# A change to a kernel

A Trainium2 kernel in raw Bass. Each change is traced through the code before it is run; then its result is given, and at the end why.

## The inputs

From the reference program:

~~~python
kernel_name = 'mk_vit_tower_d1_tok_img768_r4_b78b77'
~~~

The reference program's inputs, by name, type and shape:

~~~text
x: float32 [64, 12, 224, 224]
L0_tok_channel_weights: float32 [12, 192]
L0_attn_Wqkv_w: float32 [192, 576]
L0_attn_Wqkv_b: float32 [576]
L0_attn_sel_w: float32 [192, 2]
L0_attn_sel_b: float32 [2]
L0_attn_out_w: float32 [192, 192]
L0_attn_out_b: float32 [192]
L0_attn_temperature: float32 [1]
L0_ffn_in_weight: float32 [768, 192]
L0_ffn_in_bias: float32 [768]
L0_ffn_out_weight: float32 [768, 192]
~~~

## The kernel

This version passes the check below. Parts that the changes do not touch are left out, as marked.

~~~python
import numpy as np
import concourse.bass as bass
from concourse import mybir
from contextlib import ExitStack
B, C, IMG, PATCH, D, HEADS, HID = 64, 12, 224, 16, 192, 12, 768
N = IMG // PATCH
T = N * N
HD = D // HEADS
KSEL = int(np.ceil(np.sqrt(T)))
GB = 4
LAST = 5
NG = B // GB
BC = GB * C
SLOTS = GB * KSEL
HALF = T // 2
# ... lines 16 to 23 left out
TMC = 2 * BC + GB * AUX
FC = PR + TMC
W1 = C + 1
PAIRS = 8
PART_OF = [0, 0, 0, 1, 1, 1, 2, 2]
WPART_OF = [0, 1, 2, 0, 1, 2, 0, 1]
SK = PAIRS * W1
DH = D // 2
HP = HEADS // 2
ROWS = 2 * SLOTS
HT = HID // 128
FT = 7
FP = T // FT
OT = GB * FP
QR = 4
QB = QR * IMG
NQ = GB * C * IMG // QR // 128
TQ = 3
# ... lines 42 to 48 stand in the diff
_at = 0
for _name, _n in [("ident", 128), ("same", BC), ("bm2", SLOTS), ("bmzy", SLOTS), ("e4", SLOTS), ("bmt", GB),
                  ("r1", 1), ("iota14", KSEL), ("iota", T), ("tpos", 2), ("e13", 1), ("mh", 1),
                  ("mm", 1), ("ml", 1), ("bsel", GB), ("ones", T), ("f0", T)]:
    COLS[_name] = (_at, _at + _n)
    _at += _n
NCOLS = _at
def constants():
    k = np.zeros((128, NCOLS), np.float32)
    def col(name):
        a, b = COLS[name]
        return k[:, a:b]
    col("ident")[:] = np.eye(128)
    for b in range(GB):
        z, p = slice(b * C, b * C + C), slice(PR + b * C, PR + b * C + C)
        s = slice(b * KSEL, b * KSEL + KSEL)
        col("same")[z, z] = 1
        col("bm2")[z, s] = 1
# ... lines 67 to 78 left out
    for n in range(PAIRS):
        col("e13")[n * W1 + C] = 1
# ... lines 81 to 84 left out
class Steps:
    def __init__(self, sem, names):
        self.sem, self.names = sem, names.split()
    def at(self, group, name):
        return group * len(self.names) + (self.names.index(name) + 1)
def program(nc, x, cw, wqkv, bqkv, selw, selb, ow, ob, temp, w1t, b1, w2, consts, e48, e13r, out):
# ... lines 91 to 93 left out
    og = out.rearrange("(g b) (t i) e -> g (b t) (i e)", b=GB, i=FT)
    scratch = nc.dram_tensor("patch_sums", (NG, 128, NQ * N), f32, kind="Internal").ap()
    sums_in = scratch.rearrange("g p q -> g (p q)").rearrange("g (r q) -> g r q", r=BC)
    with ExitStack() as ctx:
# ... lines 98 to 101 left out
        def sem(name):
            return ctx.enter_context(nc.semaphore(name))
        K = sb("K", [128, NCOLS])
        def kc(name, rows=128):
            a, b = COLS[name]
            return K[0:rows, a:b]
# ... lines 108 to 113 left out
        W2 = sb("W2", [128, HT, D])
# ... lines 115 to 124 left out
        R = sb("R", [128, 2, NQ * N])
# ... lines 126 to 130 left out
        sc = {n: sb(n, [HALF, 2 * GB]) for n in ("var", "lr", "L", "t1", "t2", "s2", "al", "den", "rden", "kw", "ky")}
# ... lines 132 to 136 left out
        m8a, m8b = sb("m8a", [GB, 8]), sb("m8b", [GB, 8])
# ... lines 138 to 140 left out
        ST = [sb(f"ST{i}", [SLOTS, GB, T]) for i in range(4)]
        F = [sb(f"F{i}", [HALF, 2, FC]) for i in range(2)]
        v26, d1, d2 = (sb(n, [HALF, 4 * GB, W1]) for n in ("v26", "d1", "d2"))
# ... lines 144 to 146 left out
        act_sb = [sb(f"act{i}", [128, HT, GT]) for i in range(2)]
# ... lines 148 to 162 left out
        res, h1, xh = (sb(n, [SLOTS, D]) for n in ("res", "h1", "xh"))
        bst, mv = sb("bst", [SLOTS, 6]), sb("mv", [SLOTS, 2])
        XH = sb("XH", [DH + 1, 2, SLOTS])
        actS = sb("actS", [128, HT, SLOTS])
        OS = [sb(f"OS{i}", [SLOTS, D]) for i in range(2)]
        obuf = [sb(f"obuf{i}", [OT, FT, D]) for i in range(2)]
        psF, psA, psC = ps("psF"), ps("psA"), ps("psC")
        psO = [ps("psO0"), ps("psO1")]
        psS = ctx.enter_context(nc.psum_tensor("psS", [128, 3, 512], f32))
        w_in, w_zero = sem("weights_loaded"), sem("weights_zeroed")
        x_in = [sem(f"x_loaded{k}") for k in range(NX)]
        sums_out = [sem(f"sums_stored{k}") for k in range(2)]
        sums_back = [sem(f"sums_loaded{k}") for k in range(2)]
        y_out = [sem(f"out_stored{k}") for k in range(2)]
        passed = sem("waits_passed")
        tiles = [f"x{k}" for k in range(XT)]
        pool_L = Steps(sem("pool_halved_x"), " ".join(tiles))
        dve_L = Steps(sem("dve_summed_x"), " ".join(tiles))
        pool_P = Steps(sem("pool_token_sums"), "q01 q23 p")
        pe_A = Steps(sem("pe_tokens"), "tm zt sl st")
        dve_A = Steps(sem("dve_tokens"), "cp pr var ve z lr L D1 D0 t1 t2 s2 s3 den rden sel m8a mr1 m8b fx mr2 mk cs sr S S2 kp ST")
        act_A = Steps(sem("act_tokens"), "e fm")
        dve_R = Steps(sem("dve_rsqrt"), "h g " + " ".join(f"{n}{k}" for k in range(3) for n in "aby"))
        dve_K = Steps(sem("dve_stacks"), "al ky kw y w one mean d1 d2")
        act_K = Steps(sem("act_stacks"), "H M L k1 k2")
        pe_K = Steps(sem("pe_stacks"), "tr1 tr2")
        pe_G = Steps(sem("pe_queries"), "ga u rs")
        act_G = Steps(sem("act_queries"), "rs")
        dve_G = Steps(sem("dve_queries"), "zy rm dm ds ub0 ub1")
        pe_S = Steps(sem("pe_attention"), "sc et g gt at")
        dve_S = Steps(sem("dve_attention"), "sm mx nm ri gn g0 g1 h1 bs ba vr")
        act_S = Steps(sem("act_attention"), "e0 e1 e2 e3 e4 e5 t0 t1 t2")
        pe_C = Steps(sem("pe_chosen_ffn"), "xt f1 f2")
        dve_C = Steps(sem("dve_chosen_ffn"), "xh os")
        act_C = Steps(sem("act_chosen_ffn"), "XH ge")
        ffn = [f"n{k}" for k in range(2 * HT)]
        outs = [f"o{k}" for k in range(FT)]
        pe_F1 = Steps(sem("pe_ffn1"), " ".join(ffn))
        act_F1 = Steps(sem("act_gelu"), " ".join(ffn))
        pe_F2 = Steps(sem("pe_ffn2"), " ".join(outs))
        act_F2 = Steps(sem("act_out"), " ".join(outs))
        pe_W = Steps(sem("pe_weights"), "wt ws c sel q k v a4 b2 m1")
        splits = "h r1 ah m r2 am l al"
        dve_W = Steps(sem("dve_weights"), "wr0 ws0 wt0 ini idb mr mr2 wcr bw0 bw1 ms ms2 wcs rf wt ws cf cf2 raw sd sd2 s1 s0 tp tz tmm tmd tmb q k v a4 b2 ob m1 "
# ... lines 207 to 218 left out
        def active(p, lag):
            return not isinstance(p, int) or 0 <= p - lag < NG
        def exists(group):
            return not isinstance(group, int) or group >= 0
        def follows(group):
            return not isinstance(group, int) or group < NG
        def landed(group, par):
            return (group - par) * 8 + 16
        def tile_of(ap, i):
            return ap.rearrange("p (m i) -> p i m", i=FT)[:, i, :]
        @block.sync
        def _(sp):
# ... lines 231 to 235 left out
            sp.dma_start(K[:, :], consts).then_inc(w_in, 16)
            sp.wait_ge(dve_W.sem, dve_W.at(0, "wt0"))
            n = 1
            for b in range(GB):
                sp.dma_start(WR[b * C:b * C + C, :], cw).then_inc(w_in, 16)
                sp.dma_start(WR[PR + b * C:PR + b * C + C, :], cw).then_inc(w_in, 16)
                n += 2
            for k in range(PAIRS):
                sp.dma_start(WS[k * W1:k * W1 + C, :], cw).then_inc(w_in, 16)
                n += 1
            load_x(0, 0, 2)
            for dst, src in [
# ... lines 248 to 251 left out
                    (W2[:, :, :], w2.rearrange("(h p) e -> p h e", h=HT)),
# ... lines 253 to 259 left out
            def body(p, u, q):
                for k in range(XT):
                    if k == 3 and active(p, 1):
                        sp.wait_ge(dve_L.sem, dve_L.at(p - 1, f"x{XT - 1}"))
                        sp.dma_start(scratch[bass.ds(p - 1, 1)].rearrange("o p q -> (o p) q"),
                                     R[:, (u - 1) % 2, :]).then_inc(sums_out[(u - 1) % 2], 16)
                    if k == 5 and active(p, 1):
# ... lines 267 to 272 left out
                    if active(p, 0) and (k >= NX or not isinstance(p, int) or p):
# ... lines 274 to 280 left out
        def _(pool):
            def body(p, u, q):
                for k in range(XT):
                    if active(p, 0):
# ... lines 285 to 287 left out
                        if k == 5 and active(p, 1):
                            pool.wait_ge(pool_P.sem, pool_P.at(p - 1, "p"))
                        pool.tensor_tensor(v[:, :, 0:2, :], v[:, :, 0:2, :], v[:, :, 2:4, :], ALU.add).then_inc(pool_L.sem, 1)
                    if k == 4 and active(p, 0):
                        pool.wait_ge(pool_L.sem, pool_L.at(p, f"x{k}"))
                    if k == 4 and active(p, 1):
                        sum_quarters(p - 1, (u - 1) % 2)
            def sum_quarters(g, r):
# ... lines 296 to 301 left out
                if exists(g - 2):
                    pool.wait_ge(pe_A.sem, pe_A.at(g - 2, "tm"))
# ... lines 304 to 307 left out
        def _(pe):
# ... lines 309 to 352 left out
            def step_A(g, u, name):
                r = u % 2
                if name == "tm":
                    pe.wait_ge(pool_P.sem, pool_P.at(g, "p"))
                    if exists(g - 2):
                        pe.wait_ge(act_K.sem, act_K.at(g - 2, "k2"))
# ... lines 359 to 361 left out
                elif name == "zt":
# ... lines 363 to 366 left out
                elif name == "sl":
                    pe.wait_ge(dve_A.sem, dve_A.at(g, "sel"))
                    pe.wait_ge(act_A.sem, act_A.at(g, "fm"))
                    for k in range(2):
                        mm = pe.transpose(psA[0:GB, k * HALF:(k + 1) * HALF], TS[:, k, 1:1 + GB], kc("ident")[0:HALF, 0:HALF])
                else:
                    pe.wait_ge(dve_A.sem, dve_A.at(g, "sr"))
# ... lines 374 to 378 left out
            def step_K(g, u, name):
                k = int(name[2]) - 1
                pe.wait_ge(act_K.sem, act_K.at(g, "k1" if k else "L"))
                if not k and follows(g + 1):
                    pe.wait_ge(dve_A.sem, dve_A.at(g + 1, "ST"))
                to = psA[:, :].bitcast(bf16)
                for n in range(2 * GB):
                    c0 = (n % GB) * T + (n // GB) * HALF
                    mm = pe.transpose(to[0:SK, c0:c0 + HALF], SP[:, 2 * n + k, :, :].rearrange("p n c -> p (n c)"),
                                      identb[0:HALF, 0:HALF])
                mm.then_inc(pe_K.sem, 1)
            def step_G(g, u, name):
                r = u % 2
                if name == "ga":
                    pe.wait_ge(dve_A.sem, dve_A.at(g, "S2"))
                    if exists(g - 1):
                        pe.wait_ge(dve_S.sem, dve_S.at(g - 1, "h1"))
                    for k in range(2):
                        pe.matmul(psS[0:FR, 0, 0:SLOTS], F[r][:, k, 0:FR], Sg[:, k, 0, :], start=(k == 0), stop=(k == 1))
                    for k in range(2):
                        mm = pe.matmul(psS[0:ROWS, 0, ZR:ZR + 1 + GB], Sg[:, k, :, :].rearrange("p d s -> p (d s)"),
                                       TS[:, k, :], start=(k == 0), stop=(k == 1))
                else:
                    pe.wait_ge(dve_G.sem, dve_G.at(g, "zy"))
                    by_itself(pe)
                    for h in range(HEADS):
                        mm = pe.matmul(psS[0:ZR, 1 + h // HP, (h % HP) * SLOTS:(h % HP + 1) * SLOTS], A4[:, h, :],
                                       ZY[0:ZR, :], start=True, stop=True)
                    mm.then_inc(pe_G.sem, 1)
                    pe.wait_ge(dve_G.sem, dve_G.at(g, "dm"))
                    mm = pe.matmul(psS[0:SLOTS, 0, D:2 * D], ZY[:, :], BW[:, :], start=True, stop=True)
                mm.then_inc(pe_G.sem, 1)
            def step_S(g, u, name):
                r = u % 2
                if name == "sc":
                    pe.wait_ge(act_A.sem, act_A.at(g, "fm"))
                    pe.wait_ge(dve_G.sem, dve_G.at(g, "ub1"))
                    pe.wait_ge(act_G.sem, act_G.at(g, "rs"))
# ... lines 417 to 419 left out
                elif name == "et":
# ... lines 421 to 425 left out
                elif name == "g":
                    pe.wait_ge(act_S.sem, act_S.at(g, "t2"))
# ... lines 428 to 431 left out
                elif name == "gt":
# ... lines 433 to 442 left out
            def step_C(g, u, name):
                if name == "xt":
                    pe.wait_ge(dve_C.sem, dve_C.at(g, "xh"))
                    by_itself(pe)
                    for k in range(2):
                        mm = pe.transpose(psC[0:DH, k * SLOTS:(k + 1) * SLOTS], xh[:, k * DH:(k + 1) * DH],
                                          kc("ident")[0:SLOTS, 0:SLOTS])
                elif name == "f1":
                    pe.wait_ge(act_C.sem, act_C.at(g, "XH"))
                    for h in range(HT):
                        for k in range(2):
                            rows = slice(0, DH + 1) if k == 0 else slice(0, DH)
                            mm = pe.matmul(psC[:, h * SLOTS:(h + 1) * SLOTS], W1T[rows, k, h * 128:(h + 1) * 128],
                                           XH[rows, k, :], start=(k == 0), stop=(k == 1))
                else:
                    pe.wait_ge(act_C.sem, act_C.at(g, "ge"))
                    for h in range(HT):
                        mm = pe.matmul(psC[0:SLOTS, 0:D], actS[:, h, :], W2[:, h, :], start=(h == 0), stop=(h == HT - 1))
                mm.then_inc(pe_C.sem, 1)
            def step_F1(g, u, n):
                if n == 0:
                    pe.wait_ge(act_K.sem, act_K.at(g, "k1"))
                if exists(g if n else g - 1):
                    pe.wait_ge(act_F1.sem, act_F1.at(g if n else g - 1, f"n{(n - 1) % (2 * HT)}"))
                pe.matmul(psF[:, 0:GT // 2], M1S[:, (n // 2) * 128:(n // 2 + 1) * 128],
                          Stk1[u % 2][:, (n % 2) * (GT // 2):(n % 2 + 1) * (GT // 2)], start=True, stop=True).then_inc(pe_F1.sem, 1)
            def step_F2(g, u, n):
                i, m = n // 8, n % 8
                to = psO[(i + u) % 2][0:OT, 0:D]
                if m == 0:
                    if i == 0:
                        pe.wait_ge(act_F1.sem, act_F1.at(g, f"n{2 * HT - 1}"))
                    if exists(g if i >= 2 else g - 1):
                        pe.wait_ge(act_F2.sem, act_F2.at(g if i >= 2 else g - 1, f"o{(i - 2) % FT}"))
                if m < HT:
                    pe.matmul(to, tile_of(act_sb[u % 2][:, m, :], i), W2[:, m, :], start=(m == 0), stop=False)
                elif m == HT:
                    if i == 0:
                        pe.wait_ge(act_K.sem, act_K.at(g, "k2"))
                    pe.matmul(to, tile_of(Stk2[u][:, :], i), RS[:, :], start=False, stop=False)
                else:
                    if i == 0:
# ... lines 485 to 516 stand in the diff
            periods(nc.tensor, body, 6)
        @block.scalar
        def _(act):
            def step_A(g, u, name):
                if name == "e":
                    act.wait_ge(dve_A.sem, dve_A.at(g, "D0"))
                    act.activation(Ex2[:, :, :], Dm[:, :, :], ACT.Exp).then_inc(act_A.sem, 1)
                else:
                    act.wait_ge(pe_A.sem, pe_A.at(g, "zt"))
                    if exists(g - 2):
                        act.wait_ge(pe_S.sem, pe_S.at(g - 2, "sc"))
                    act.activation(FM[u % 2][:, :], psA[0:ZR, 0:T], ACT.Copy).then_inc(act_A.sem, 1)
            def step_K(g, u, name):
                if name in "HML":
                    act.wait_ge(dve_K.sem, dve_K.at(g, {"H": "mean", "M": "d1", "L": "d2"}[name]))
                    if name == "H" and exists(g - 1):
                        act.wait_ge(pe_K.sem, pe_K.at(g - 1, "tr2"))
                    src, n0, n1 = {"H": (v26, 0, 3), "M": (d1, 3, 6), "L": (d2, 6, 8)}[name]
                    act.activation(SP[:, :, n0:n1, :], src[:, :, :].unsqueeze(2).broadcast_to([HALF, 4 * GB, n1 - n0, W1]),
                                   ACT.Copy).then_inc(act_K.sem, 1)
                elif name == "k1":
                    act.wait_ge(pe_K.sem, pe_K.at(g, "tr1"))
                    if exists(g - 2):
                        act.wait_ge(pe_F1.sem, pe_F1.at(g - 2, f"n{2 * HT - 1}"))
                    act.activation(Stk1[u % 2][:, :], psA[:, :].bitcast(bf16)[0:SK, 0:GT], ACT.Copy).then_inc(act_K.sem, 1)
                else:
                    act.wait_ge(pe_K.sem, pe_K.at(g, "tr2"))
                    act.activation(Stk2[u][:, :], psA[:, :].bitcast(bf16)[0:SK, 0:GT], ACT.Copy).then_inc(act_K.sem, 1)
            def step_G(g, u, name):
                act.wait_ge(pe_G.sem, pe_G.at(g, "rs"))
                act.activation(res[:, :], psS[0:SLOTS, 0, D:2 * D], ACT.Copy).then_inc(act_G.sem, 1)
            def step_S(g, u, name):
                if name == "exp":
                    act.wait_ge(dve_S.sem, dve_S.at(g, "nm"))
                    for j in range(HP):
                        act.activation(Sm[:, j, :], Sm[:, j, :], ACT.Exp, bias=nm[:, j:j + 1],
                                       accum_out=rsum[:, j:j + 1]).then_inc(act_S.sem, 1)
                else:
                    act.wait_ge(pe_S.sem, pe_S.at(g, "et"))
                    if exists(g - 1):
                        act.wait_ge(pe_S.sem, pe_S.at(g - 1, "g"))
                    for n in range(3):
                        act.activation(ET[:, 4 * n:4 * n + 4, :], psS[0:HALF, n, 0:4 * ROWS]
                                       .rearrange("p (k s) -> p k s", k=4), ACT.Copy).then_inc(act_S.sem, 1)
            def step_C(g, u, name):
                if name == "XH":
                    act.wait_ge(pe_C.sem, pe_C.at(g, "xt"))
                    act.activation(XH[0:DH, :, :], psC[0:DH, 0:2 * SLOTS].rearrange("p (k s) -> p k s", k=2),
                                   ACT.Copy).then_inc(act_C.sem, 1)
                else:
                    act.wait_ge(pe_C.sem, pe_C.at(g, "f1"))
                    act.activation(actS[:, :, :], psC[:, 0:HT * SLOTS].rearrange("p (h s) -> p h s", h=HT),
                                   ACT.Gelu).then_inc(act_C.sem, 1)
            def step_F1(g, u, n):
                act.wait_ge(pe_F1.sem, pe_F1.at(g, f"n{n}"))
                act.activation(act_sb[u % 2][:, n // 2, (n % 2) * (GT // 2):(n % 2 + 1) * (GT // 2)],
                               psF[:, 0:GT // 2], ACT.Gelu).then_inc(act_F1.sem, 1)
            def step_F2(g, u, i):
                act.wait_ge(pe_F2.sem, pe_F2.at(g, f"o{i}"))
                if i == 3:
                    if exists(g - 1):
                        act.wait_ge(y_out[(u - 1) % 2], landed(g - 1, (u - 1) % 2))
                act.activation(obuf[u % 2][:, i, :], psO[(i + u) % 2][0:OT, 0:D], ACT.Copy).then_inc(act_F2.sem, 1)
                if i == FT - 1:
# ... lines 581 to 610 stand in the diff
            def weights_zeroed():
                dve.memset(WR[:, :], 0.0).then_inc(dve_W.sem, 1)
                dve.memset(WS[:, :], 0.0).then_inc(dve_W.sem, 1)
                dve.memset(XH[:, :, :], 1.0).then_inc(dve_W.sem, 1)
            def weights_first():
                dve.wait_ge(w_in, NW_IN * 16)
                for t in P:
                    dve.tensor_copy(t[:, :], kc("f0", PF))
                for t in F:
                    dve.memset(t[:, :, 0:Z1], 0.0)
                    dve.memset(t[:, :, Z1 + 1:PR], 0.0)
                    dve.memset(t[:, :, Z1:Z1 + 1], 1.0)
                dve.memset(rx[:, :], 1.0)
                dve.memset(sl1[:, :], -7.0)
                dve.tensor_copy(TS[:, :, 0], kc("tpos", HALF))
                dve.memset(m8b[:, :], -7.0).then_inc(dve_W.sem, 1)
                dve.tensor_copy(identb[:, :], kc("ident")).then_inc(dve_W.sem, 1)
                dve.tensor_reduce(mean_r[:, :], WR[:, :], AX.X, ALU.add).then_inc(dve_W.sem, 1)
                dve.wait_ge(dve_W.sem, dve_W.at(0, "mr"))
                dve.tensor_scalar(mean_r[:, :], mean_r[:, :], 1.0 / D, None, ALU.mult).then_inc(dve_W.sem, 1)
                dve.wait_ge(dve_W.sem, dve_W.at(0, "mr2"))
# ... lines 632 to 650 left out
                dve.wait_ge(pe_W.sem, pe_W.at(0, "sel"))
# ... lines 652 to 668 left out
            def weights_heads():
                banks = [(psS[:, 0], psS[:, 1]), (psS[:, 2], psA[:, :]), (psC[:, :], psO[1][:, :])]
                for m, (name, to) in enumerate([("q", MqT), ("k", MkT), ("v", MvT)]):
                    dve.wait_ge(pe_W.sem, pe_W.at(0, name))
                    for k in range(2):
                        ins = dve.tensor_copy(to[:, k * HP:(k + 1) * HP, :],
                                              banks[m][k][0:HD, 0:HP * ZR].rearrange("p (h c) -> p h c", h=HP))
                    ins.then_inc(dve_W.sem, 1)
                dve.wait_ge(pe_W.sem, pe_W.at(0, "a4"))
                for k in range(2):
                    ins = dve.tensor_scalar(A4[:, k * HP:(k + 1) * HP, :], (psA, psC)[k][0:ZR, 0:HP * ZR]
                                            .rearrange("p (h c) -> p h c", h=HP), float(HD) ** -0.5, None, ALU.mult)
                ins.then_inc(dve_W.sem, 1)
                dve.wait_ge(pe_W.sem, pe_W.at(0, "b2"))
                dve.tensor_copy(B2[:, :, :].rearrange("p (k j) e -> p k (j e)", k=3), psS[:, :, 0:2 * D]).then_inc(dve_W.sem, 1)
                dve.wait_ge(dve_W.sem, dve_W.at(0, "b2"))
                dve.scalar_tensor_tensor(out=B2[0:ZR, 0, :], in0=OB[:, :], scalar=kc("f0", ZR)[:, 0:1], in1=B2[0:ZR, 0, :],
                                         op0=ALU.mult, op1=ALU.add).then_inc(dve_W.sem, 1)
            def weights_ffn():
# ... lines 688 to 692 left out
                for t, f, to, n in (("M", M1f, M1S, HID), ("R", WS, RS, D)):
                    part, rest = M1h[:, 0:n], M1r[:, 0:n]
                    dve.tensor_copy(part, f[:, :]).then_inc(dve_W.sem, 1)
                    dve.wait_ge(dve_W.sem, dve_W.at(0, "h" + t))
                    dve.tensor_tensor(rest, f[:, :], part, ALU.subtract).then_inc(dve_W.sem, 1)
                    dve.tensor_scalar(to[:, :], part, kc("mh", SK), None, ALU.mult).then_inc(dve_W.sem, 1)
                    dve.wait_ge(dve_W.sem, dve_W.at(0, "ah" + t))
                    dve.tensor_copy(part, rest).then_inc(dve_W.sem, 1)
                    dve.wait_ge(dve_W.sem, dve_W.at(0, "m" + t))
                    dve.tensor_tensor(rest, rest, part, ALU.subtract).then_inc(dve_W.sem, 1)
                    dve.scalar_tensor_tensor(out=to[:, :], in0=part, scalar=kc("mm", SK), in1=to[:, :],
                                               op0=ALU.mult, op1=ALU.add).then_inc(dve_W.sem, 1)
                    dve.wait_ge(dve_W.sem, dve_W.at(0, "am" + t))
                    dve.tensor_copy(part, rest).then_inc(dve_W.sem, 1)
                    dve.wait_ge(dve_W.sem, dve_W.at(0, "l" + t))
                    dve.scalar_tensor_tensor(out=to[:, :], in0=part, scalar=kc("ml", SK), in1=to[:, :],
                                               op0=ALU.mult, op1=ALU.add).then_inc(dve_W.sem, 1)
                    dve.wait_ge(dve_W.sem, dve_W.at(0, "al" + t))
            def sum_tile(g, u, k):
                dve.wait_ge(pool_L.sem, pool_L.at(g, f"x{k}"))
                if k == 0:
                    if exists(g - 2):
                        dve.wait_ge(sums_out[u % 2], landed(g - 2, u % 2))
                v = X[:, (XT * u + k) % NX, :].rearrange("p (q r j l) -> p q j r l", q=TQ, r=QR, j=N)
                dve.tensor_reduce(R[:, u % 2, k * TQ * N:(k + 1) * TQ * N].rearrange("p (q j) -> p q j", q=TQ),
                                  v[:, :, :, 0:2, :], AX.XY, ALU.add).then_inc(dve_L.sem, 1)
            def rsqrt(p):
                g = p - 2
                if active(p, 2):
                    dve.wait_ge(dve_A.sem, dve_A.at(g, "ve"))
                elif active(p, 3):
                    dve.wait_ge(dve_A.sem, dve_A.at(g - 1, "s3"))
                if active(p, 4):
                    dve.wait_ge(dve_S.sem, dve_S.at(g - 2, "vr"))
                dve.tensor_scalar(rh[:, :], rx[:, :], -0.5, None, ALU.mult).then_inc(dve_R.sem, 1)
                dve.tensor_scalar(ry[:, :].bitcast(i32), rx[:, :].bitcast(i32), -0.5, float(0x5F3759DF),
                                  ALU.mult, ALU.add).then_inc(dve_R.sem, 1)
                for k in range(3):
                    dve.wait_ge(dve_R.sem, dve_R.at(g, f"y{k - 1}" if k else "g"))
                    dve.tensor_tensor(ra[:, :], ry[:, :], ry[:, :], ALU.mult).then_inc(dve_R.sem, 1)
                    dve.wait_ge(dve_R.sem, dve_R.at(g, f"a{k}"))
                    dve.tensor_tensor(rb[:, :], ra[:, :], rh[:, :], ALU.mult).then_inc(dve_R.sem, 1)
                    dve.wait_ge(dve_R.sem, dve_R.at(g, f"b{k}"))
                    dve.scalar_tensor_tensor(out=ry[:, :], in0=rb[:, :], scalar=1.5, in1=ry[:, :],
                                             op0=ALU.add, op1=ALU.mult).then_inc(dve_R.sem, 1)
                dve.wait_ge(dve_R.sem, dve_R.at(g, "y2"))
            def kb(t):
                return t.rearrange("p (k b) -> p k b", k=2)
            def by_c(t):
                return kb(t).unsqueeze(3).broadcast_to([HALF, 2, GB, C])
# ... lines 743 to 746 left out
            def stage_A(g, u, part):
                f = F[u % 2]
                p, aux = features(u)
                if part == "var":
                    dve.wait_ge(pe_A.sem, pe_A.at(g, "tm"))
# ... lines 752 to 754 left out
                    dve.wait_ge(dve_A.sem, dve_A.at(g, "cp"))
                    dve.tensor_tensor(prod[:, :, :], f[:, :, PR:FR], f[:, :, FR:FR + BC], ALU.mult).then_inc(dve_A.sem, 1)
                    dve.wait_ge(dve_A.sem, dve_A.at(g, "pr"))
                    dve.tensor_reduce(sc["var"][:, :], prod[:, :, :].rearrange("p k (b c) -> p (k b) c", c=C), AX.X, ALU.add).then_inc(dve_A.sem, 1)
                    dve.wait_ge(dve_A.sem, dve_A.at(g, "var"))
                    dve.tensor_scalar(rx[:, NORM1], sc["var"][:, :], EPS, None, ALU.add).then_inc(dve_A.sem, 1)
                elif part == "z":
                    dve.tensor_tensor(f[:, :, 0:BC].rearrange("p k (b c) -> p k b c", b=GB), p, by_c(ry[:, NORM1]), ALU.mult).then_inc(dve_A.sem, 1)
                    dve.tensor_tensor(kb(sc["lr"][:, :]), kb(ry[:, NORM1]), aux[:, :, :, 1], ALU.mult).then_inc(dve_A.sem, 1)
                    dve.wait_ge(dve_A.sem, dve_A.at(g, "lr"))
                    dve.tensor_tensor(kb(sc["L"][:, :]), kb(sc["lr"][:, :]), aux[:, :, :, 2], ALU.add).then_inc(dve_A.sem, 1)
                    dve.wait_ge(dve_A.sem, dve_A.at(g, "L"))
                    dve.tensor_scalar(Dm[:, 1, :], sc["L"][:, :], 0.0, None, ALU.min).then_inc(dve_A.sem, 1)
                    dve.tensor_scalar(Dm[:, 0, :], sc["L"][:, :], -1.0, 0.0, ALU.mult, ALU.min).then_inc(dve_A.sem, 1)
                elif part == "var2":
                    dve.tensor_scalar(sc["t1"][:, :], ry[:, NORM1], 1.0, None, ALU.add).then_inc(dve_A.sem, 1)
                    dve.wait_ge(dve_A.sem, dve_A.at(g, "t1"))
                    dve.tensor_tensor(sc["t2"][:, :], sc["t1"][:, :], sc["t1"][:, :], ALU.mult).then_inc(dve_A.sem, 1)
                    dve.wait_ge(dve_A.sem, dve_A.at(g, "t2"))
                    dve.tensor_tensor(sc["s2"][:, :], sc["t2"][:, :], sc["var"][:, :], ALU.mult).then_inc(dve_A.sem, 1)
                    dve.wait_ge(dve_A.sem, dve_A.at(g, "s2"))
                    dve.tensor_scalar(rx[:, NORM2], sc["s2"][:, :], EPS, None, ALU.add).then_inc(dve_A.sem, 1)
                elif part == "sel":
                    dve.wait_ge(act_A.sem, act_A.at(g, "e"))
                    dve.tensor_tensor(sc["den"][:, :], Ex2[:, 0, :], Ex2[:, 1, :], ALU.add).then_inc(dve_A.sem, 1)
                    dve.wait_ge(dve_A.sem, dve_A.at(g, "den"))
                    dve.reciprocal(sc["rden"][:, :], sc["den"][:, :]).then_inc(dve_A.sem, 1)
                    dve.wait_ge(dve_A.sem, dve_A.at(g, "rden"))
                    dve.tensor_tensor(TS[:, :, 1:1 + GB], kb(Ex2[:, 1, :]), kb(sc["rden"][:, :]), ALU.mult).then_inc(dve_A.sem, 1)
                elif part == "top":
                    dve.wait_ge(pe_A.sem, pe_A.at(g, "sl"))
                    by_itself(dve)
                    dve.max(m8a[:, :], psA[0:GB, 0:T]).then_inc(dve_A.sem, 1)
                    dve.wait_ge(dve_A.sem, dve_A.at(g, "m8a"))
                    by_itself(dve)
                    dve.match_replace(sl1[:, 0:T], m8a[:, :], psA[0:GB, 0:T], -1.0).then_inc(dve_A.sem, 1)
                    dve.wait_ge(dve_A.sem, dve_A.at(g, "mr1"))
                    by_itself(dve)
                    dve.max(m8b[:, :], sl1[:, :]).then_inc(dve_A.sem, 1)
                    dve.wait_ge(dve_A.sem, dve_A.at(g, "m8b"))
                    dve.memset(m8b[:, KSEL - 8:8], -7.0).then_inc(dve_A.sem, 1)
                    dve.wait_ge(dve_A.sem, dve_A.at(g, "fx"))
                    by_itself(dve)
                    dve.match_replace(sl2[:, :], m8b[:, :], sl1[:, :], -1.0).then_inc(dve_A.sem, 1)
                    dve.wait_ge(dve_A.sem, dve_A.at(g, "mr2"))
                    dve.tensor_scalar(mask[:, :], sl2[:, 0:T], 0.0, None, ALU.is_lt).then_inc(dve_A.sem, 1)
                    dve.wait_ge(dve_A.sem, dve_A.at(g, "mk"))
                    dve.tensor_tensor_scan(cum[:, :], kc("ones", GB), mask[:, :], 0.0, ALU.mult, ALU.add).then_inc(dve_A.sem, 1)
                    dve.wait_ge(dve_A.sem, dve_A.at(g, "cs"))
                    dve.tensor_tensor(srow[:, :], cum[:, :], mask[:, :], ALU.mult).then_inc(dve_A.sem, 1)
                else:
                    dve.wait_ge(pe_A.sem, pe_A.at(g, "st"))
# ... lines 807 to 813 left out
                    dve.scalar_tensor_tensor(out=ST[u][:, :, :], in0=psA[0:SLOTS, 0:T].unsqueeze(1).broadcast_to([SLOTS, GB, T]),
                                             scalar=kc("r1", SLOTS), in1=kc("bmt", SLOTS).unsqueeze(2).broadcast_to([SLOTS, GB, T]),
                                             op0=ALU.is_equal, op1=ALU.mult).then_inc(dve_A.sem, 1)
            def stage_K(g, u, part):
                if part == "v":
                    p, aux = features(u)
                    dve.tensor_tensor(sc["al"][:, :], sc["t1"][:, :], ry[:, NORM2], ALU.mult).then_inc(dve_K.sem, 1)
                    dve.tensor_tensor(sc["ky"][:, :], sc["t1"][:, :], keep[:, :], ALU.mult).then_inc(dve_K.sem, 1)
                    dve.wait_ge(dve_K.sem, dve_K.at(g, "al"))
                    dve.tensor_tensor(sc["kw"][:, :], sc["al"][:, :], keep[:, :], ALU.mult).then_inc(dve_K.sem, 1)
                    v = v26[:, :, :].rearrange("p (k b s) c -> p s k b c", k=2, b=GB)
                    dve.wait_ge(dve_K.sem, dve_K.at(g, "ky"))
                    dve.tensor_tensor(v[:, 1, :, :, 0:C], p, by_c(sc["ky"][:, :]), ALU.mult).then_inc(dve_K.sem, 1)
                    dve.wait_ge(dve_K.sem, dve_K.at(g, "kw"))
                    dve.tensor_tensor(v[:, 0, :, :, 0:C], p, by_c(sc["kw"][:, :]), ALU.mult).then_inc(dve_K.sem, 1)
                    dve.tensor_copy(v[:, 0, :, :, C], kb(keep[:, :])).then_inc(dve_K.sem, 1)
                    dve.tensor_tensor(v[:, 1, :, :, C], aux[:, :, :, 0], kb(keep[:, :]), ALU.mult).then_inc(dve_K.sem, 1)
                elif part == "d1":
                    dve.wait_ge(act_K.sem, act_K.at(g, "H"))
                    dve.tensor_tensor(d1[:, :, :], v26[:, :, :], SP[:, :, 0, :], ALU.subtract).then_inc(dve_K.sem, 1)
                else:
                    dve.wait_ge(act_K.sem, act_K.at(g, "M"))
                    dve.tensor_tensor(d2[:, :, :], d1[:, :, :], SP[:, :, 3, :], ALU.subtract).then_inc(dve_K.sem, 1)
            def stage_G(g, u, part):
                if part == "ga":
                    dve.wait_ge(pe_G.sem, pe_G.at(g, "ga"))
# ... lines 840 to 849 left out
            def stage_S(g, u, part):
                if part == "sc":
                    dve.wait_ge(pe_S.sem, pe_S.at(g, "sc"))
# ... lines 853 to 860 left out
                elif part == "g":
# ... lines 862 to 867 left out
                elif part == "gt":
                    dve.wait_ge(pe_S.sem, pe_S.at(g, "gt"))
# ... lines 870 to 872 left out
                                          kc("bm2", ZR).unsqueeze(1).unsqueeze(1).broadcast_to([ZR, 2, 3, SLOTS]), ALU.mult).then_inc(dve_S.sem, 1)
                else:
                    dve.wait_ge(pe_S.sem, pe_S.at(g, "at"))
                    dve.wait_ge(act_G.sem, act_G.at(g, "rs"))
                    if exists(g - 1):
                        dve.wait_ge(dve_C.sem, dve_C.at(g - 1, "os"))
                    dve.scalar_tensor_tensor(out=h1[:, :], in0=psS[0:SLOTS, 0, 0:D], scalar=dsel[:, 0:1], in1=res[:, :],
                                             op0=ALU.mult, op1=ALU.add).then_inc(dve_S.sem, 1)
                    dve.wait_ge(dve_S.sem, dve_S.at(g, "h1"))
                    dve.bn_stats(bst[:, :], h1[:, :]).then_inc(dve_S.sem, 1)
                    dve.wait_ge(dve_S.sem, dve_S.at(g, "bs"))
                    by_itself(dve)
                    dve.bn_aggr(mv[:, :], bst[:, :]).then_inc(dve_S.sem, 1)
                    dve.wait_ge(dve_S.sem, dve_S.at(g, "ba"))
                    dve.tensor_scalar(rx[0:SLOTS, NORMC], mv[:, 1:2], EPS, None, ALU.add).then_inc(dve_S.sem, 1)
            def stage_C(g, u, part):
                if part == "xh":
                    dve.tensor_scalar(xh[:, :], h1[:, :], mv[:, 0:1], ry[0:SLOTS, NORMC], ALU.subtract, ALU.mult).then_inc(dve_C.sem, 1)
# ... lines 891 to 921 stand in the diff
           L0_attn_out_b, L0_attn_temperature, L0_ffn_in_weight, L0_ffn_in_bias, L0_ffn_out_weight):
    import concourse.bacc as bacc
    from concourse.bass_utils import run_bass_kernel_spmd as run
    e48, e13r = np.zeros((1, FR), np.float32), np.zeros((1, SK), np.float32)
    e48[0, Z1] = 1
    e13r[0, C::W1] = 1
    arrays = {
        "x": x, "cw": L0_tok_channel_weights, "wqkv": L0_attn_Wqkv_w, "bqkv": np.reshape(L0_attn_Wqkv_b, (1, -1)),
        "selw": L0_attn_sel_w, "selb": np.reshape(L0_attn_sel_b, (1, -1)), "ow": L0_attn_out_w,
        "ob": np.reshape(L0_attn_out_b, (1, -1)), "temp": np.reshape(L0_attn_temperature, (1, 1)),
        "w1t": np.transpose(L0_ffn_in_weight), "b1": np.reshape(L0_ffn_in_bias, (1, -1)), "w2": L0_ffn_out_weight,
        "consts": constants(), "e48": e48, "e13r": e13r,
    }
    arrays = {f"in_{k}": np.ascontiguousarray(v) for k, v in arrays.items()}
    nc = bacc.Bacc("TRN2", target_bir_lowering=False, num_devices=1)
    args = [nc.dram_tensor(k, v.shape, mybir.dt.from_np(v.dtype), kind="ExternalInput").ap() for k, v in arrays.items()]
    args.append(nc.dram_tensor("out_0", (B, T, D), mybir.dt.float32, kind="ExternalOutput").ap())
    program(nc, *args)
    return run(nc, [arrays], core_ids=[0]).results[0]["out_0"]
~~~

## The check

Each version is built for the chip and then run in the instruction-level simulator with its race detector on. The run must end, and the outputs must be finite and agree with the reference within bounds. A version can fail by a data race, a semaphore race, a deadlock, NaN or inf, wrong values, a read of memory that it has not written, or a refusal by the build. The simulator fills memory that was never written with NaN and refuses most reads of bytes that still belong to an earlier tile.

## Change 1, to the kernel above

~~~diff
--- before.py
+++ after.py
@@ -42,7 +42,9 @@
 XT = NQ // TQ
 NX = 4
 NR = 4 * GB + 1
-AT_F1 = [0, 1, 2, 3, 4, 5, 11, 13, 15, 17, 19, 21]
+AT_F1 = [0, 1, 2, 3, 10, 11, 12, 13, 14, 15, 16, 17]
+IN_F2 = [3, 3, 0, 1, 5, 3, 5, 0, 4, 3, 3, 0, 0, 0, 3, 0, 0, 3, 0, 2, 5, 4, 5, 4]
+PLAN = len(IN_F2)
 EPS = 1e-5
 NEG = -10000.0
 COLS = {}
@@ -485,32 +487,22 @@
                         pe.wait_ge(dve_C.sem, dve_C.at(g, "os"))
                     pe.matmul(to, tile_of(ST[u][:, :, :].rearrange("p b t -> p (b t)"), i), OS[u % 2][:, :],
                               start=False, stop=True).then_inc(pe_F2.sem, 1)
-            plan_A, plan_K, plan_G = {0: "tm", 3: "zt", 5: "sl", 7: "st"}, {9: "tr1", 10: "tr2"}, {10: "ga", 11: "u"}
-            plan_S, plan_C = {1: "sc", 5: "et", 6: "g", 7: "gt", 8: "at"}, {3: "xt", 5: "f1", 8: "f2"}
-            n_F2 = 8 * FT
+            plan = {0: ["A tm"], 2: ["S sc"], 5: ["A zt", "C xt"], 7: ["A sl", "C f1"], 9: ["S et"], 11: ["S g", "A st"],
+                    12: ["C f2"], 13: ["S gt"], 15: ["S at"], 16: ["K tr1"], 17: ["G ga"], 18: ["G u"], 19: ["K tr2"]}
+            stages = {"A": (step_A, 2), "G": (step_G, 2), "K": (step_K, 3), "S": (step_S, 3), "C": (step_C, 4)}
             def body(p, u, q):
                 done = 0
-                for s in range(2 * HT):
-                    for part in range(2):
-                        if part == 0:
-                            if s in plan_A and active(p, 2):
-                                step_A(p - 2, (u - 2) % 4, plan_A[s])
-                            if s in plan_C and active(p, 4):
-                                step_C(p - 4, (u - 4) % 4, plan_C[s])
-                        else:
-                            if s in plan_S and active(p, 3):
-                                step_S(p - 3, (u - 3) % 4, plan_S[s])
-                            if s in plan_K and active(p, 3):
-                                step_K(p - 3, (u - 3) % 4, plan_K[s])
-                            if s in plan_G and active(p, 2):
-                                step_G(p - 2, (u - 2) % 4, plan_G[s])
-                        if 2 * s + part in AT_F1 and active(p, 4):
-                            step_F1(p - 4, (u - 4) % 4, AT_F1.index(2 * s + part))
-                        upto = n_F2 * (2 * s + part + 1) // (4 * HT)
-                        while done < upto:
-                            if active(p, 5):
-                                step_F2(p - 5, (u - 5) % 4, done)
-                            done += 1
+                for s in range(PLAN):
+                    for what in plan.get(s, []):
+                        step, lag = stages[what[0]]
+                        if active(p, lag):
+                            step(p - lag, (u - lag) % 4, what[2:])
+                    if s in AT_F1 and active(p, 4):
+                        step_F1(p - 4, (u - 4) % 4, AT_F1.index(s))
+                    for n in range(done, done + IN_F2[s]):
+                        if active(p, 5):
+                            step_F2(p - 5, (u - 5) % 4, n)
+                    done += IN_F2[s]
             pe.wait_ge(w_in, NW_IN * 16)
             weights()
             pe.wait_ge(dve_W.sem, dve_W.at(0, "alR"))
@@ -581,30 +573,22 @@
                     act.wait_ge(act_F2.sem, act_F2.at(g, f"o{i}"))
                     act.dma_start(og[bass.ds(g, 1)].rearrange("o p q -> (o p) q"),
                                   obuf[u % 2][:, :, :].rearrange("p i e -> p (i e)")).then_inc(y_out[u % 2], 16)
-            plan_A, plan_K = {3: "e", 4: "fm"}, {4: "H", 5: "M", 7: "L", 9: "k1", 10: "k2"}
-            plan_S, plan_C = {3: "exp", 5: "t"}, {4: "XH", 6: "ge"}
+            plan = {4: ["A e"], 5: ["A fm", "C XH"], 6: ["S exp"], 8: ["K H"], 9: ["S t"], 10: ["C ge"], 11: ["K M"],
+                    13: ["K L"], 16: ["K k1"], 18: ["G rs"], 19: ["K k2"]}
+            stages = {"A": (step_A, 2), "G": (step_G, 2), "K": (step_K, 3), "S": (step_S, 3), "C": (step_C, 4)}
             def body(p, u, q):
                 done = 0
-                for s in range(2 * HT):
-                    for part in range(2):
-                        if part == 0:
-                            if s in plan_S and active(p, 3):
-                                step_S(p - 3, (u - 3) % 4, plan_S[s])
-                            if s in plan_A and active(p, 2):
-                                step_A(p - 2, (u - 2) % 4, plan_A[s])
-                            if s in plan_C and active(p, 4):
-                                step_C(p - 4, (u - 4) % 4, plan_C[s])
-                        elif s in plan_K and active(p, 3):
-                            step_K(p - 3, (u - 3) % 4, plan_K[s])
-                        elif s == 11 and active(p, 2):
-                            step_G(p - 2, (u - 2) % 4, "rs")
-                        if 2 * s + part in AT_F1 and active(p, 4):
-                            step_F1(p - 4, (u - 4) % 4, AT_F1.index(2 * s + part))
-                        upto = 8 * FT * (2 * s + part + 1) // (4 * HT) // 8
-                        while done < upto:
-                            if active(p, 5):
-                                step_F2(p - 5, (u - 5) % 4, done)
-                            done += 1
+                for s in range(PLAN):
+                    for what in plan.get(s, []):
+                        step, lag = stages[what[0]]
+                        if active(p, lag):
+                            step(p - lag, (u - lag) % 4, what[2:])
+                    if s in AT_F1 and active(p, 4):
+                        step_F1(p - 4, (u - 4) % 4, AT_F1.index(s))
+                    for i in range(done // 8, (done + IN_F2[s]) // 8):
+                        if active(p, 5):
+                            step_F2(p - 5, (u - 5) % 4, i)
+                    done += IN_F2[s]
             periods(nc.scalar, body, 6)
         @block.vector
         def _(dve):
@@ -891,31 +875,28 @@
                 else:
                     dve.wait_ge(pe_C.sem, pe_C.at(g, "f2"))
                     dve.tensor_tensor(OS[u % 2][:, :], psC[0:SLOTS, 0:D], h1[:, :], ALU.add).then_inc(dve_C.sem, 1)
-            plan = {
-                0: ["L0"], 1: ["A var", "S sc"], 2: ["R", "A z", "C xh", "L1"], 3: ["K v", "A var2"], 4: ["A sel", "L2"],
-                5: ["K d1", "A top"], 6: ["S g", "L3"], 7: ["K d2", "S gt", "L4"], 8: ["A slots", "C os", "S at"],
-                9: ["L5"], 10: ["G ga"], 11: ["G u", "L6"]}
+            plan = ["A var", "R", "A z", "C xh", "S sc", "A sel", "K v", "L0", "A top", "K d1", "L1", "A slots", "S g", "K d2",
+                    "A var2", "S gt", "C os", "L2", "S at", "L3", "G ga", "L4", "G u", "L5", "L6"]
             stages = {"A": (stage_A, 2), "K": (stage_K, 3), "G": (stage_G, 2), "S": (stage_S, 3), "C": (stage_C, 4)}
             def body(p, u, q):
-                for s in range(2 * HT):
-                    for what in plan[s]:
-                        if what[0] == "L":
-                            if isinstance(p, int) and p == 0:
-                                if what == "L2":
-                                    weights_first()
-                                elif what == "L3":
-                                    weights_heads()
-                                elif what == "L4":
-                                    weights_ffn()
-                            if active(p, 0):
-                                sum_tile(p, u, int(what[1]))
-                        elif what == "R":
-                            if active(p, 2) or active(p, 3) or active(p, 4):
-                                rsqrt(p)
-                        else:
-                            stage, lag = stages[what[0]]
-                            if active(p, lag):
-                                stage(p - lag, (u - lag) % 4, what[2:])
+                for what in plan:
+                    if what[0] == "L":
+                        if isinstance(p, int) and p == 0:
+                            if what == "L2":
+                                weights_first()
+                            elif what == "L3":
+                                weights_heads()
+                            elif what == "L4":
+                                weights_ffn()
+                        if active(p, 0):
+                            sum_tile(p, u, int(what[1]))
+                    elif what == "R":
+                        if active(p, 2) or active(p, 3) or active(p, 4):
+                            rsqrt(p)
+                    else:
+                        stage, lag = stages[what[0]]
+                        if active(p, lag):
+                            stage(p - lag, (u - lag) % 4, what[2:])
             weights_zeroed()
             periods(nc.vector, body, 4)
 def kernel(x, L0_tok_channel_weights, L0_attn_Wqkv_w, L0_attn_Wqkv_b, L0_attn_sel_w, L0_attn_sel_b, L0_attn_out_w,
~~~

### Trace

1. Hunks in order.
 - Constants: `AT_F1` gets new slots, and `IN_F2` and `PLAN` are added.
 - PE body: one loop over `PLAN` slots replaces the `s`/`part` loops. It touches psF, psA, psC, psS, psO and the `pe_*` semaphores.
 - ScalarE body: the same rewrite, touching the `act_*` semaphores.
 - VectorE: `plan` becomes a flat list of 25 entries. It reorders the stages that increment `dve_A`, `dve_K`, `dve_G`, `dve_S`, `dve_C`, `dve_R` and `dve_L`. No line of `Steps`, of any stage, or of any buffer changes.

2. Constants. The running totals of `IN_F2` are 3, 6, 6, 7, 12, 15, 20, 20, 24, 27, 30, 30, 30, 30, 33, 33, 33, 36, 36, 38, 43, 47, 52, 56. That is 24 entries, ending at 56 = 8·7, so `step_F2` runs n = 0..55, each once. `AT_F1` has 12 entries = `2 * HT` with HT = 6, all below 24. On ScalarE `range(done // 8, (done + IN_F2[s]) // 8)` yields i = 0 when the total reaches 12, 1 at 20, 2 at 24, 3 at 33, 4 at 43, 5 at 52, 6 at 56. Seven copies, in order. Both counts hold.

3. PE plan. Does the order within each PE semaphore still match its names? `pe_A` "tm zt sl st" is at slots 0, 5, 7, 11. `pe_K` "tr1 tr2" is at 16 and 19. `pe_G` "ga u rs" is at 17 and 18, where u gives two increments. `pe_S` "sc et g gt at" is at 2, 9, 11, 13, 15. `pe_C` "xt f1 f2" is at 5, 7, 12. Every list is in order.

4. ScalarE plan. `act_A` "e fm" is at 4 and 5. `act_K` "H M L k1 k2" is at 8, 11, 13, 16, 19. `act_S` e0..e5 is at 6 and t0..t2 at 9. `act_C` "XH ge" is at 5 and 10. `act_G` is at 18. These also agree.

5. VectorE plan, the same question. `dve_K`: v, d1, d2 in that order. `dve_S`: sc, g, gt, at in that order. `dve_C`: xh before os. `dve_G`: ga before u. `dve_L`: L0..L6 rising, with `weights_first`, `weights_heads` and `weights_ffn` still at L2, L3, L4. That leaves `dve_A`. Its names are "cp pr var ve z lr L D1 D0 t1 t2 s2 s3 den rden sel m8a …", 28 of them. In the old plan `A z` stood in slot 2, `A var2` in slot 3, `A sel` in slot 4. In the new list `A sel`, `A top` and `A slots` all precede `A var2`. So t1, t2, s2, s3 are now incremented after ST, while the names still place them before den.

6. What values do the waits ask for? `at` returns `group * len(self.names) + (self.names.index(name) + 1)`. For group 0: D0 = 9, t1 = 10, t2 = 11, s2 = 12, s3 = 13, den = 14, rden = 15, sel = 16. The question is whether something else can raise `dve_A.sem` by the missing four before den is awaited.

7. Hand run, p = 0 and p = 1. `active(p, 2)` is false, so no A stage runs. VectorE sums groups 0 and 1 and builds the weights at p = 0; `dve_A` stays 0.

8. Hand run, p = 2, g = 0.
 - `A var`: PE issues `tm` at slot 0 after `pool_P`. The printed increments are pr and var; ve follows, and cp is awaited by name in `dve.wait_ge(dve_A.sem, dve_A.at(g, "cp"))`. The increment line of cp and of ve lies in or beside lines 752 to 754, which are left out in part. The name list allots them values 1 and 4.
 - `R`: waits `dve_A.at(0, "ve")` = 4, then runs the rsqrt steps on `dve_R`.
 - `A z`: z = 5, lr = 6, L = 7, D1 = 8, D0 = 9. Its inner waits at 6 and 7 are met.
 - `C xh` and `S sc` are inactive at p = 2.
 - `A sel`: `act_A.at(0, "e")` = 1. ScalarE reaches slot 4 with only `A e` active before it, waits for D0 = 9, which is met, and increments. Then `tensor_tensor(sc["den"]…)` increments `dve_A` to 10.
 - Next line: `dve.wait_ge(dve_A.sem, dve_A.at(g, "den"))`, which wants 14.

9. A correction to step 8: the printed `tensor_scalar(rx[:, NORM1], …)` itself carries the ve increment, so only cp's lines are unseen. The printed waits on cp and the passing counts fix cp at one increment, and `dve_A` enters `A sel` at 9.

10. Can the wait for 14 be met? Every visible increment of `dve_A.sem` is on VectorE, in the stages of group order. The next four would be rden, sel, m8a and mr1, and they stand behind this wait in the same instruction stream. `A var2`, which would bring t1..s3, stands nine entries later. Waiting VectorE issues none of them, and no other engine's printed code increments this semaphore. The value stays at 10. This is certain, on every schedule.

11. What then stops? PE is at slot 7 in `step_A` "sl", waiting for `dve_A.at(0, "sel")` = 16. ScalarE passes `fm` and goes on to `G rs`, awaiting `pe_G`. SP lacks `dve_L` increments of group 2, since L0 comes after `A sel`, and Pool then lacks the loads of group 2 that SP would issue behind that wait. Everything halts.

12. Could something fail earlier? Before p = 2 the order of loads, `sum_tile` and weight stages relative to each other is unchanged, and each sum still waits on `pool_L`. At p = 2 PE reaches only `tm` and `zt`, each gated by pool or `dve_A` values (`z` = 5 comes in the right place). The `psA` read by `fm` waits on `pe_A.at(0, "zt")`. No unordered access shows up.

13. Remaining places, briefly. `K v` reads `sc["t1"]` and `NORM2` of the previous group and precedes `A var2` in the new list too, so that data order is kept. `tr1` awaits `ST` of group g + 1, but no group gets that far.

14. Forecast: the first fault met is the self-wait in `A sel` at p = 2, 10 against 14, in an unconditional path. VectorE blocks on its own later increments and the run does not end. A deadlock is expected, well ahead of any possible PSUM or value fault from the new schedule.

Verdict before the run: it deadlocks (chance of passing: 3 in 100).

### Result

The version deadlocked.

~~~text
DeadlockException: Deadlock detected!
simulate(): machine quiescent with 20 timeline(s) still parked — deadlock:
  core 0 I-121: parked on SemWait { wait: SyncWait { sync_type: semaphore, id: 114, ant_name: Some("dve_summed_x"), wait_mode: sem_ge_imm, wait_value: Some(15), wait_reg: None }, receive_overhead_ns: 0 }
  core 0 I-3101: parked on SemWait { wait: SyncWait { sync_type: semaphore, id: 123, ant_name: Some("pe_queries"), wait_mode: sem_ge_imm, wait_value: Some(3), wait_reg: None }, receive_overhead_ns: 8 }
  core 0 I-4268: parked on SemWait { wait: SyncWait { sync_type: semaphore, id: 117, ant_name: Some("dve_tokens"), wait_mode: sem_ge_imm, wait_value: Some(14), wait_reg: None }, receive_overhead_ns: 7 }
[cut]
~~~

## Trying a fix

Steps 5 and 10 found it: I-4268, parked on `dve_tokens` at 14, is the `den` wait; `dve_summed_x` at 15 and `pe_queries` at 3 follow. The repair must match names to the new order: `t1 t2 s2 s3` go after `ST`, keeping the plan.

~~~diff
--- before.py
+++ after.py
@@ -183,5 +183,5 @@
         pool_P = Steps(sem("pool_token_sums"), "q01 q23 p")
         pe_A = Steps(sem("pe_tokens"), "tm zt sl st")
-        dve_A = Steps(sem("dve_tokens"), "cp pr var ve z lr L D1 D0 t1 t2 s2 s3 den rden sel m8a mr1 m8b fx mr2 mk cs sr S S2 kp ST")
+        dve_A = Steps(sem("dve_tokens"), "cp pr var ve z lr L D1 D0 den rden sel m8a mr1 m8b fx mr2 mk cs sr S S2 kp ST t1 t2 s2 s3")
         act_A = Steps(sem("act_tokens"), "e fm")
         dve_R = Steps(sem("dve_rsqrt"), "h g " + " ".join(f"{n}{k}" for k in range(3) for n in "aby"))
~~~

With 28 names still per group, `den` becomes 10, which its own instruction reaches, and `s3` becomes 28, the group's last increment. `K v` and `R` read the previous group's `t1` and `NORM2` before `A var2` replaces them. Waits by name follow the list. The risk is what the deadlock hid: a cross-engine cycle or PSUM hazard in the new schedule, including left-out lines. The printed waits show none, so passing is likely. Chance of passing: 84 in 100.

The patched version passed the check.

The run confirms the renumbered list together with the whole new schedule; it tested no plan or slot table alone, and the patched version was not run on a chip. The patch cures the fault: the waits by name now follow the new order. It adds no wait and gives up no part of the change. The other name lists that the trace compares agree with their plans, so no further printed place needs mending.

## Why change 1 failed

The rule is in `Steps.at`: a target is the group number times the length of the list, plus the name's place in the list, so the list must give the order in which the increments are issued. Before the change `A var2` ran in slot 3 and `A sel` in slot 4, which matched the old list and protected these waits.

A chip would hang too: the Trainium skill's page on debugging hangs lists unsatisfiable semaphore waits as a cause (not run).

The trace in hindsight. The forecast before the run was right, and step 10 decided it. Step 8 was false in placing the ve increment in or beside the left-out lines 752 to 754; step 9 corrected that from the printed `rx[:, NORM1]` line.

Steps 8 and 9 rest on left-out lines for cp, step 12 for the waits of `zt`, and step 11 for the Pool and SP waits on group 2. The PE wait in step 11 is not among the printed lines of the message, so it stays likely. The patched version passed, so no second fault in the new schedule showed behind the deadlock.

To carry over. When a change reorders the stages of one engine and semaphore targets are computed from a list of names, compare that list with the new order of increments, name by name, including names that belong to a moved stage.
